# A change to a kernel

A Trainium2 kernel in raw Bass. Each change is traced through the code before it is run; then its result is given, and at the end why.

## The inputs

From the reference program:

~~~python
kernel_name = 'mk_adaln_attn_ffn_d2_seqx_r8_e5ac83'
~~~

The reference program's inputs, by name, type and shape:

~~~text
x: float32 [8, 128, 512]
itok_B_1_14: int32 [8]
itok_B_3_7: int32 [8]
itok_B_9_3973: int32 [8]
itok_Bx16_0_63: int32 [8, 16]
itok_B_207_1644: int32 [8]
L0_cond_weight: float32 [16, 512, 512]
L0_attn_Wq: float32 [512, 512]
L0_attn_Wk: float32 [512, 512]
L0_attn_Wv: float32 [512, 512]
L0_attn_Wo: float32 [512, 512]
L0_cond2_A: float32 [8, 512, 16]
L0_cond2_B: float32 [8, 16, 512]
L0_ffn_A_w: float32 [512, 512]
L0_ffn_B_w: float32 [512, 512]
L0_ffn_Wq_w: float32 [16, 512]
L0_ffn_keys: float32 [64, 16]
L1_cond_conv_w: float32 [1, 1, 5]
L1_attn_w_qkv: float32 [512, 6144]
L1_attn_w_o: float32 [4096, 512]
L1_cond2_Wq: float32 [4096, 512]
L1_cond2_Wk: float32 [1024, 512]
L1_cond2_Wv: float32 [1024, 512]
L1_cond2_Wo: float32 [512, 4096]
L1_cond2_q_norm_w: float32 [128]
L1_cond2_k_norm_w: float32 [128]
L1_cond2_k_cache: float32 [64, 32, 8, 128]
L1_cond2_v_cache: float32 [64, 32, 8, 128]
L1_ffn_gamma: float32 [512]
L1_ffn_beta: float32 [512]
L1_ffn_w1: float32 [512, 512]
L1_ffn_b1: float32 [512]
L1_ffn_w3: float32 [512, 512]
L1_ffn_b3: float32 [512]
~~~

## The kernel

This version passes the check below. Parts that the changes do not touch are left out, as marked.

~~~python
from contextlib import ExitStack
import numpy as np
import concourse.bass as bass
from concourse import mybir
ALU = mybir.AluOpType
ACT = mybir.ActivationFunctionType
AX = mybir.AxisListType.X
F32 = mybir.dt.float32
F32R = mybir.dt.float32r
BF16 = mybir.dt.bfloat16
I32 = mybir.dt.int32
P = 128
B = 8
D = 512
# ... lines 15 to 44 left out
NKEPT, NCONST0 = (max(b for _, b in _cols.values()) for _cols in (CONST_COLS, CONST0_COLS))
# ... lines 46 to 81 left out
    def link(self, ins, after=None):
# ... lines 83 to 93 left out
def build(nc, T):
    ctx = ExitStack()
    with ctx:
# ... lines 97 to 101 left out
        def bank(k, n=512, a=0):
            return PS[:, k, a:a + n]
        consts = sb("consts", [P, NKEPT])
        x_res = sb("x_res", [P, B, D])
        identb = sb("identb", [P, P], BF16)
# ... lines 107 to 256 left out
        def pe_layer0(pe, turn_gated, project_q_head, project_kv1, turn_k1, scores1, turn_probs1, weigh1, project_out1):
# ... lines 258 to 300 left out
            def scores(b, u):
# ... lines 302 to 322 left out
                for c in range(4):
                    for r in range(4):
                        rows = slice(32 * r, 32 * r + 32)
                        pe.matmul(heads(PS[32 * c:32 * c + 32, r, :], 4), identb[rows, rows],
# ... lines 327 to 569 left out
        def dve_layer0(dve, lo_of_gated, lo_of_weights1, lo_of_v1, softmax_max1, normalise1, lo_of_probs1, lo_of_o1, add1):
# ... lines 571 to 656 left out
            def masks():
# ... lines 658 to 664 left out
                dve.tensor_copy(identb[:], ident).then_inc(s_msk, 1)
# ... lines 666 to 1025 left out
        s_chp = sem("pool_chain")
# ... lines 1027 to 1153 left out
        s_dr, s_act, s_gelu = sem("linear1_read"), sem("gelu_input"), sem("gelu")
        s_ev, s_dq, s_fin = sem("linear2_scaled"), sem("linear2_dequantised"), sem("sequence_done")
        s_root, s_ctr = sem("row_roots"), sem("rows_centred")
        s_var, s_ln, s_fi = sem("variances"), sem("rows_normalised"), sem("quant_inputs_loaded")
        def hbank(k, half=0):
            return bank(k).bitcast(BF16)[:, half * D:(half + 1) * D]
        def sp_attentions(sp):
# ... lines 1161 to 1207 left out
            sp.dma_start(wT16.rearrange("p w t n -> p (w t n)"),
                         wT_kept.rearrange("p w t n -> p (w t n)")).then_inc(s_fi, 16)
            sp.dma_start(wrow.rearrange("p w n -> p (w n)"), step_kept.partition_broadcast(P)).then_inc(s_fi, 16)
            sp.wait_ge(a2_wol, GH * G)
            for w, (bias, ln) in enumerate((("b1", "gamma"), ("b3", "beta"))):
                sp.dma_start(lnrow[:, w, :], T[ln].partition_broadcast(P)).then_inc(s_fi, 16)
                sp.dma_start(brow[:, w, :], T[bias].partition_broadcast(P)).then_inc(s_fi, 16)
        wT16 = area(0, KT * D).bitcast(BF16).rearrange("p (w t n) -> p w t n", w=2, t=KT)
# ... lines 1216 to 1241 left out
        def pe_attentions(pe):
# ... lines 1243 to 1367 left out
            def turn_unit(n):
                pe.wait_ge(s_hq, n + 1)
                wait(pe, s_hTc, n)
                for k in range(KT):
                    mm = pe.transpose(hbank(7)[:, k * P:(k + 1) * P], unit_q16[n % 2][:, k * P:(k + 1) * P], identb[:])
# ... lines 1373 to 1480 left out
                for j, (a, e) in enumerate(PARTS):
                    mm = pe.matmul(bank(6), v[a], prT2[e][:, n % 3, :, :].rearrange("p h n -> p (h n)"),
                                   start=(c == 0 and j == 0), stop=(c == CHUNKS and j == 2))
                mm.then_inc(a2_pv, 1)
            def project_out(i):
                pe.wait_ge(a2_ol, i + 1)
                pe.wait_ge(a2_wol, GH * (i // B + 1))
                wait(pe, a2_acc, i)
                if i + 1 < ITEMS:
                    pe.wait_ge(a2_max, 4 * (i + 1) + 4)
                for h in range(GH):
                    for j, (a, c) in enumerate(PARTS):
                        mm = pe.matmul(bank(0), o2[a][:, h, :], w_out[c][:, h, :],
                                       start=(h == 0 and j == 0), stop=(h == GH - 1 and j == 2))
                mm.then_inc(a2_out, 1)
            def step(i):
                scores(i)
                if i + 1 < ITEMS:
                    project_kv(i + 1)
                    turn_cached_k(i + 1)
                if i >= 1:
                    project_out(i - 1)
                else:
                    project_out1(ITEMS - 1)
                if i + ITEMS - FROM_X < B:
                    turn_x(i + ITEMS - FROM_X)
                turn_probs(i, 0)
                turn_probs(i, 1)
                more = i + 2 < ITEMS
                if more:
                    project_q(i + 2, (0, 1))
                if i + 1 < ITEMS:
                    turn_q(i + 1)
                weigh(i, 0)
                turn_probs(i, 2)
                if more:
                    project_q(i + 2, (2,))
                weigh(i, 1)
                if i + 1 < ITEMS:
                    turn_k(i + 1)
                turn_probs(i, 3)
                turn_probs(i, 4)
                b = i - LAST
                if b >= 4:
                    turn_hidden(b - 4, 1, i)
                if more:
                    project_q(i + 2, (3,))
                if b >= 2:
                    turn_hidden(b - 2, 0, i)
                weigh(i, 2)
                if b >= 2:
                    linear(b - 2, 0, 0, i)
                if b >= 4:
                    linear(b - 4, 1, 2, i)
                weigh(i, 3)
                weigh(i, 4)
            def turn_hidden(b, w, i=None, bk=3):
                n = NTH[b, w]
                pe.wait_ge(s_hq, n + 1)
                if i is not None and i + 1 < ITEMS:
                    pe.wait_ge(a2_kcl, i + 2)
                else:
                    pe.wait_ge(a2_max, 4 * ITEMS)
                if i is None:
                    pe.wait_ge(s_hTc, NTH[b - 1, w] + 1)
                    if b == B - 1 and w == 0:
                        pe.wait_ge(a2_acc, ITEMS)
                    elif b == B - 1:
                        pe.wait_ge(s_dr, B - 1)
                for k in range(KT):
                    mm = pe.transpose(hbank(bk, w)[:, k * P:(k + 1) * P], h16[w][:, k * P:(k + 1) * P], identb[:])
                mm.then_inc(s_hT, 1)
            def linear(b, w, bk, i=None):
                pe.wait_ge(s_hTc, NTH[b, w] + 1)
                pe.wait_ge(s_fi, 16 * 6)
                if i is not None and w == 0:
                    pe.wait_ge(a2_acc, i)
                elif i is not None and i + 1 < ITEMS:
                    pe.wait_ge(a2_kTl, i + 2)
                for k in range(KT):
# ... lines 1561 to 1566 stand in the diff
                turn_hidden(6, 0, bk=1)
# ... lines 1568 to 1579 stand in the diff
                step1(i)
            for i in range(ITEMS):
                step(i)
            quantised_end()
        def dve_attentions(dve):
            ch = Chain(dve, s_ch2)
            hh = HD // 2
            def lo_of_gated(b):
                dve.wait_ge(a1_xh, b + 1)
                dve.tensor_tensor(x_lo[:, :, b, :], heads(bank(X_BANK[b]), KT), x_hi[:, :, b, :],
                                  ALU.subtract).then_inc(a1_xl, 1)
            def lo_of_weights1(g, part):
                if (g, part) == (1, 0):
                    dve.wait_ge(a1_wl, QPARTS)
                dve.wait_ge(a1_wh, QPARTS * g + part + 1)
                a, b = (part * P, part * P + P) if part < GH else (GH * HD, QKV)
                dve.tensor_tensor(w_qkv[1][:, :, a:b], stage_qkv[:, :, a:b], w_qkv[0][:, :, a:b],
                                  ALU.subtract).then_inc(a1_wl, 1)
            def lo_of_out_weights1(g, h):
                if (g, h) == (1, 0):
                    dve.wait_ge(a1_wol, GH)
                dve.wait_ge(a1_woh, GH * g + h + 1)
                dve.tensor_tensor(w_out[1][:, h, :], stage_out[:, h, :], w_out[0][:, h, :],
                                  ALU.subtract).then_inc(a1_wol, 1)
            def add_alibi1(i):
                g = i // B
                dve.wait_ge(s_alibi, 16 * (g * GH // ALIBI_PART + 1))
                dve.wait_ge(a1_sc, i + 1)
                ch.mark(dve.tensor_tensor(heads(pr1(i), GH), heads(bank(0), GH), alibi[:, g * GH:(g + 1) * GH, :],
                                          ALU.add))
            def row_max1(i):
                dve.wait_ge(ch.sem, ch.n)
                dve.tensor_reduce(nm1, heads(pr1(i), GH), AX, ALU.min).then_inc(a1_max, 1)
            def softmax_max1(i):
                add_alibi1(i)
                row_max1(i)
            def normalise1(i):
                dve.wait_ge(a1_ex, i + 1)
                ch.link(dve.reciprocal(ri1, rs1))
                dve.tensor_tensor(heads(pr1(i), GH), heads(pr1(i), GH), ri1.unsqueeze(2).broadcast_to([P, GH, P]),
                                  ALU.mult).then_inc(a1_n, 1)
            def add1(i):
                dve.wait_ge(a1_out, i + 1)
                dve.tensor_tensor(x_res[:, i % B, :], bank(0 if i == ITEMS - 1 else 5), x_res[:, i % B, :],
                                  ALU.add).then_inc(a1_acc, 1)
            def lo_of_v1(n):
                dve.wait_ge(a1_kvc, 2 * n + 2)
                dve.tensor_tensor(vo2[1][:, n % 2, :], bank(2, P, P), vo2[0][:, n % 2, :], ALU.subtract).then_inc(a1_vl, 1)
            def lo_of_probs1(i):
                dve.wait_ge(a1_pTh, i + 1)
                dve.tensor_tensor(prT2[1][:, i % 2, :, :].rearrange("p h n -> p (h n)"), bank(4),
                                  prT2[0][:, i % 2, :, :].rearrange("p h n -> p (h n)"), ALU.subtract).then_inc(a1_pTl, 1)
            def lo_of_o1(i):
                dve.wait_ge(a1_oh, i + 1)
                dve.tensor_tensor(o2[1][:].rearrange("p h n -> p (h n)"), bank(6),
                                  o2[0][:].rearrange("p h n -> p (h n)"), ALU.subtract).then_inc(a1_ol, 1)
            def step1(i):
                g, b = group_of(i)
                if i not in AHEAD:
                    softmax_max1(i)
                if i in UNIT_ITEM:
                    unit_steps(UNIT_ITEM.index(i))
                if i - 1 in UNIT_ITEM:
                    quantise_unit(UNIT_ITEM.index(i - 1))
                if i == ITEMS - 5:
                    lo_of_weights(0, 0)
                    lo_of_weights(0, 1)
                if i == ITEMS - 4:
                    lo_of_weights(0, 2)
                if i == ITEMS - 3:
                    lo_of_weights(0, 3)
                if i == ITEMS - 2:
                    dve.wait_ge(s_rope, 1)
                    spread_q(0)
                normalise1(i)
                if b == B - 2 and g < G - 1:
                    lo_of_weights1(g + 1, GH)
                if i >= FROM_X:
                    lo_of_x(i - FROM_X)
                if i == ITEMS - 2:
# ... lines 1660 to 1801 left out
            def step(i):
# ... lines 1803 to 1806 left out
                if q >= 4:
                    hidden_steps(q - 4, 1)
                if q >= 2:
                    hidden_steps(q - 2, 0)
# ... lines 1811 to 1854 left out
                        lo_of_out_weights(g, h)
                if new_weights:
                    lo_of_weights(g + 1, 4)
                if b == B - 3 and g < G - 1:
                    for part in range(3):
                        lo_of_weights(g + 1, part)
                if q >= 1:
                    centre(q - 1)
                    scale_rows(q - 1)
                if q >= 2:
                    dequantise1(q - 2, 0)
            def variance(b):
                if b == 0:
                    dve.wait_ge(a2_kv, LAST + 2)
                    ch.mark(dve.memset(magic[:, 0:1], MAGIC))
                    ch.mark(dve.memset(magic[:, 1:2], -MAGIC))
                dve.wait_ge(a2_acc, LAST + b + 1)
                ch.link(dve.bn_stats(stats[:, b, :], acc2[:, b, :]))
                ch.link(dve.bn_aggr(mv[:, b, :], stats[:, b, :]))
                dve.tensor_scalar(qvar[:, b:b + 1], mv[:, b, 1:2], EPS_LN, None, ALU.add).then_inc(s_var, 1)
            def centre(b):
                dve.wait_ge(s_var, b + 1)
                if b == 0:
                    dve.wait_ge(s_fi, 16 * 6)
                dve.scalar_tensor_tensor(out=acc2[:, b, :], in0=acc2[:, b, :], scalar=mv[:, b, 0:1], in1=lnrow[:, 0, :],
                                         op0=ALU.subtract, op1=ALU.mult).then_inc(s_ctr, 1)
            def hidden_steps(b, w):
                n = NTH[b, w] - UNITS_Q
                if w == 0:
                    dve.wait_ge(s_ln, b + 1)
                else:
                    dve.wait_ge(s_gelu, b + 1)
                row_steps(qstep[:, n:n + 1], qinv[:, n:n + 1], acc2[:, b, :])
            def to_steps(b, w):
                dve.wait_ge(s_qa, NTH[b, w] - UNITS_Q + 1)
                if b:
                    dve.wait_ge(s_hT, NTH[b - 1, w] + 1)
                dve.tensor_scalar(h16[w], acc2[:, b, :], MAGIC, None, ALU.subtract).then_inc(s_hq, 1)
            def quantise_hidden(b, w):
                n = NTH[b, w] - UNITS_Q
                dve.wait_ge(s_qs, NTH[b, w] + 1)
                ch.link(dve.tensor_scalar(acc2[:, b, :], acc2[:, b, :], qinv[:, n:n + 1], MAGIC, ALU.mult, ALU.add))
                dve.wait_ge(s_hT, NTH[b - 1, w] + 1)
                dve.wait_ge(s_hq, NTH[b, w])
                dve.tensor_scalar(h16[w], acc2[:, b, :], MAGIC, None, ALU.subtract).then_inc(s_hq, 1)
            def dequantise1(b, bk):
                n = NTH[b, 0] - UNITS_Q
                dve.wait_ge(s_lin[0], b + 1)
                dve.wait_ge(s_fi, 16 * 6)
                if b == B - 1:
                    dve.wait_ge(s_dr, b)
                dve.scalar_tensor_tensor(out=acc2[:, b, :], in0=bank(bk), scalar=qstep[:, n:n + 1], in1=wrow[:, 0, :],
                                         op0=ALU.mult, op1=ALU.mult).then_inc(s_dr, 1)
                if b == B - 1:
                    dve.wait_ge(s_act, b)
                    dve.wait_ge(s_dr, b + 1)
                    dve.tensor_tensor(acc2[:, b, :], acc2[:, b, :], brow[:, 0, :], ALU.add).then_inc(s_act, 1)
            def scale_rows(b):
                dve.wait_ge(s_root, b + 1)
                dve.wait_ge(s_ctr, b + 1)
                dve.scalar_tensor_tensor(out=acc2[:, b, :], in0=acc2[:, b, :], scalar=qrstd[:, b:b + 1],
                                         in1=lnrow[:, 1, :], op0=ALU.mult, op1=ALU.add).then_inc(s_ln, 1)
            def dequantise2(b, bk):
                n = NTH[b, 1] - UNITS_Q
                dve.wait_ge(s_lin[1], b + 1)
                dve.wait_ge(s_root, B)
                ch.link(dve.scalar_tensor_tensor(out=acc2[:, b, :], in0=bank(bk), scalar=qstep[:, n:n + 1],
                                                 in1=wrow[:, 1, :], op0=ALU.mult, op1=ALU.mult))
                dve.tensor_tensor(x_res[:, b, :], acc2[:, b, :], x_res[:, b, :], ALU.add).then_inc(s_fin, 1)
            def add_hidden(b):
                dve.wait_ge(s_dq, b + 1)
                dve.tensor_tensor(x_res[:, b, :], acc2[:, b, :], x_res[:, b, :], ALU.add).then_inc(s_fin, 1)
            def quantised_end():
                hidden_steps(4, 1)
                lo_of_o(ITEMS - 1)
                hidden_steps(6, 0)
                to_steps(4, 1)
                to_steps(6, 0)
                hidden_steps(5, 1)
                add_hidden(3)
# ... lines 1935 to 1948 stand in the diff
                dequantise2(6, 5)
                dequantise2(7, 7)
            dve_layer0(dve, lo_of_gated, lo_of_weights1, lo_of_v1, softmax_max1, normalise1, lo_of_probs1, lo_of_o1, add1)
            for i in range(GH, ITEMS):
                step1(i)
            dve.wait_ge(s_rope, 1)
            dve.wait_ge(a2_mask, 2 * B)
            for i in range(ITEMS):
                step(i)
            quantised_end()
        def act_attentions(act):
            def gate(b):
                act.wait_ge(s_g8, b + 1)
                if b == 0:
                    act.wait_ge(s_rot, 2 * B)
                    act.wait_ge(s_ang, 2)
                wait(act, a1_xT, b - 1)
                act.activation(hb[:, b % 2, :], x_res[:, b, :], ACT.Copy, scale=gate8[:, b:b + 1]).then_inc(a1_g, 1)
            def hi_of_gated(b):
                act.wait_ge(a1_xT, b + 1)
                act.activation(x_hi[:, :, b, :], heads(bank(X_BANK[b]), KT), ACT.Copy).then_inc(a1_xh, 1)
            def hi_of_weights1(g, part):
                act.wait_ge(a1_w, 16 * (g + 1))
                a, b = (part * P, part * P + P) if part < GH else (GH * HD, QKV)
                if g == 0:
                    act.wait_ge(s_qkv, 3 * B if part == GH else 3 * B - 2)
                elif part < GH:
                    act.wait_ge(a1_q, B * g - GH + part + 1)
                else:
                    act.wait_ge(a1_kv, B * g)
                act.activation(w_qkv[0][:, :, a:b], stage_qkv[:, :, a:b], ACT.Copy).then_inc(a1_wh, 1)
            def hi_of_out_weights1(g, h):
                act.wait_ge(a1_wo, 16 * (g + 1))
                if g:
                    act.wait_ge(a1_out, B * g)
                else:
                    act.wait_ge(s_out, B)
                act.activation(w_out[0][:, h, :], stage_out[:, h, :], ACT.Copy).then_inc(a1_woh, 1)
            def q_head_copy(n):
                u, r = unit_of(n)
                act.wait_ge(a1_q, n + 1)
                wait(act, a1_sc, GH * (u - 1))
                act.activation(qT1[u % 2][:, r, :, :].rearrange("p b n -> p (b n)"),
                               bank(HEAD_BANK[n] if n < 2 * GH else 1), ACT.Copy).then_inc(a1_qc, 1)
            def kv_copies1(n):
                act.wait_ge(a1_kv, n + 1)
                act.activation(kn1[:, n % 2, :], bank(2, P), ACT.Copy).then_inc(a1_kvc, 1)
                act.activation(vo2[0][:, n % 2, :], bank(2, P, P), ACT.Copy).then_inc(a1_kvc, 1)
            def kT_copy1(n):
                act.wait_ge(a1_kT, n + 1)
                act.activation(kT1[:, n % 2, :], bank(3, P), ACT.Copy, scale=-float(HD) ** -0.5).then_inc(a1_kTc, 1)
            def exps1(i):
                act.wait_ge(a1_max, i + 1)
                for h in range(GH):
                    op = act.activation(pr1(i)[:, h * P:(h + 1) * P], pr1(i)[:, h * P:(h + 1) * P], ACT.Exp,
                                        bias=nm1[:, h:h + 1], scale=-1.0, accum_out=rs1[:, h:h + 1])
                op.then_inc(a1_ex, 1)
            def hi_of_probs1(i):
                act.wait_ge(a1_pT, i + 1)
                act.activation(prT2[0][:, i % 2, :, :].rearrange("p h n -> p (h n)"), bank(4), ACT.Copy).then_inc(a1_pTh, 1)
            def hi_of_o1(i):
                act.wait_ge(a1_pv, i + 1)
                wait(act, a1_out, i)
                act.activation(o2[0][:].rearrange("p h n -> p (h n)"), bank(6), ACT.Copy).then_inc(a1_oh, 1)
            def step1(i):
                g, b = group_of(i)
                if i == ITEMS - 5:
                    hi_of_weights(0, 0)
                    hi_of_weights(0, 1)
                if i == ITEMS - 4:
                    hi_of_weights(0, 2)
                if i == ITEMS - 3:
                    hi_of_weights(0, 3)
                if i == ITEMS - 1:
                    k_squares(0)
                exps1(i)
                if i >= FROM_X:
                    hi_of_x(i - FROM_X)
                if i + 1 < ITEMS:
                    kv_copies1(i + 1)
# ... lines 2029 to 2137 left out
            def step(i):
# ... lines 2139 to 2144 left out
                q = i - LAST
                if q >= 4:
                    scale_hidden(q - 4, 1)
                for h in range(GH):
                    exp(i, h)
                if more:
                    k_squares(i + 1)
                    hi_of_own_v(i + 1)
                normalise(i, 2)
                normalise(i, 3)
                if q >= 2:
                    scale_hidden(q - 2, 0)
                if more:
                    hi_of_cached_k(i + 1)
                if i + ITEMS - FROM_X < B:
                    hi_of_x(i + ITEMS - FROM_X)
                hi_of_probs(i, 0)
                hi_of_probs(i, 1)
                if more:
                    hi_of_q(i + 1)
                if new_out:
                    hi_of_out_weights(g, 0)
                hi_of_probs(i, 2)
                if new_out:
                    hi_of_out_weights(g, 1)
                if new_weights:
                    hi_of_weights(g + 1, 3)
                if more:
                    hi_of_own_k(i + 1)
                hi_of_probs(i, 3)
                hi_of_probs(i, 4)
                if new_out:
                    hi_of_out_weights(g, 2)
                    hi_of_out_weights(g, 3)
                if new_weights:
                    hi_of_weights(g + 1, 4)
                if b == B - 3 and g < G - 1:
                    for part in range(3):
                        hi_of_weights(g + 1, part)
                if q >= 4:
                    hidden_copy(q - 4, 1, upto=NTH[q - 2, 0] + 1)
                if q >= 2:
                    hidden_copy(q - 2, 0)
                if q >= 3:
                    gelu(q - 3)
                if after:
                    q_squares(i + 2)
                if q >= 4:
                    scale_linear2(q - 4, 2)
                if q >= 3 and more:
                    act.activation(idle, qinv[:, 0:1], ACT.Exp)
            def scale_hidden(b, w):
                n = NTH[b, w] - UNITS_Q
                act.wait_ge(s_qs, NTH[b, w] + 1)
                act.activation(acc2[:, b, :], acc2[:, b, :], ACT.Identity, bias=magic[:, 0:1],
                               scale=qinv[:, n:n + 1]).then_inc(s_qa, 1)
            def to_bf16_6():
                b, w = 6, 1
                act.wait_ge(s_qa, NTH[7, 0] - UNITS_Q + 1)
                act.wait_ge(s_hT, NTH[b - 1, w] + 1)
                act.wait_ge(s_hq, NTH[b, w])
                act.activation(h16[w], acc2[:, b, :], ACT.Identity, bias=magic[:, 1:2]).then_inc(s_hq, 1)
            def hidden_copy(b, w, bk=3, upto=0):
                act.wait_ge(s_hT, max(NTH[b, w] + 1, upto))
                if b:
                    act.wait_ge(s_lin[w], b)
                act.activation(hT16[w], hbank(bk, w), ACT.Copy).then_inc(s_hTc, 1)
            def gelu(b):
                act.wait_ge(s_act, b + 1)
                act.activation(acc2[:, b, :], acc2[:, b, :], ACT.Gelu).then_inc(s_gelu, 1)
            def scale_linear2(b, bk):
                n = NTH[b, 1] - UNITS_Q
                act.wait_ge(s_lin[1], b + 1)
                act.activation(acc2[:, b, :], bank(bk), ACT.Copy, scale=qstep[:, n:n + 1]).then_inc(s_ev, 1)
            def quantised_end():
                hi_of_o(ITEMS - 1)
                scale_hidden(4, 1)
                scale_hidden(6, 0)
                gelu(5)
                hidden_copy(4, 1)
# ... lines 2225 to 2236 stand in the diff
            for i in range(GH, ITEMS):
                step1(i)
            for i in range(ITEMS):
                step(i)
            quantised_end()
        def pool_paged(pool):
            ch = Chain(pool, s_chp, counted["pool"])
            def load_keys(n):
                g, b = group_of(n)
                wait(pool, a2_kcT, n)
                for c in range(CHUNKS):
                    pool.indirect_dma_start(out=kcache[:, c, :], out_offset=None, in_=T["kcache"],
                                            in_offset=bass.IndirectOffsetOnAxis(ap=rows[:, g, b, c:c + 1], axis=0)
                                            ).then_inc(a2_kg, 16)
            def load_values(n, cs=range(CHUNKS)):
                g, b = group_of(n)
                wait(pool, a2_vcl, n)
                for c in cs:
                    pool.indirect_dma_start(out=vcache[:, c, :], out_offset=None, in_=T["vcache"],
                                            in_offset=bass.IndirectOffsetOnAxis(ap=rows[:, g, b, c:c + 1], axis=0)
                                            ).then_inc(a2_vg, 16)
            def lo_of_cached_v(n):
                pool.wait_ge(a2_vch, n + 1)
                pool.tensor_tensor(vc2[1][:].rearrange("p c d -> p (c d)"), vcache[:].rearrange("p c d -> p (c d)"),
                                   vc2[0][:].rearrange("p c d -> p (c d)"), ALU.subtract).then_inc(a2_vcl, 1)
            def factors(n):
                pool.wait_ge(a2_sqq, n + 1)
                pool.wait_ge(a2_sqk, n + 1)
                wait(pool, a2_kr, n)
                ch.link(pool.tensor_tensor(rtm[:, 0:5], ssq[:, 0:5], halves[:, 0:5], ALU.add))
                pool.tensor_tensor(rs5[:, 0:5], rtm[:, 0:5], halves[:, 8:13], ALU.pow).then_inc(a2_root, 1)
            def root(b):
                pool.wait_ge(s_var, b + 1)
                pool.tensor_tensor(qrstd[:, b:b + 1], qvar[:, b:b + 1], halves[:, 8:9], ALU.pow).then_inc(s_root, 1)
            def add_bias1(b):
# ... lines 2272 to 2279 stand in the diff
                pool.wait_ge(s_ev, b + 1)
                pool.tensor_tensor(rows, rows, wrow[:, 1, :], ALU.mult).then_inc(s_dq, 1)
            pool.wait_ge(a1_acc, ITEMS - B)
            load_keys(0)
            pool.wait_ge(a1_sc, ITEMS)
            load_values(0, (0, 1))
            factors(0)
            load_values(0, (2, 3))
            load_keys(1)
            for i in range(ITEMS):
                lo_of_cached_v(i)
                if i + 1 < ITEMS:
                    load_values(i + 1)
                    factors(i + 1)
                if i + 2 < ITEMS:
                    load_keys(i + 2)
                q = i - LAST
                if q >= 1:
                    root(q - 1)
                if q >= 2:
# ... lines 2300 to 2308 stand in the diff
            for b in range(0, B):
                sp.wait_ge(s_fin, b + 1)
                sp.dma_start(T["out"][bass.ds(b, 1), :, :].rearrange("b s d -> s b d"),
                             x_res[:, bass.ds(b, 1), :]).then_inc(s_store, 16)
            sp.wait_ge(s_store, 16 * B)
        block = ctx.enter_context(nc.Block())
        @block.sync
        def _(sp):
            sp_layer0(sp)
            sp_attentions(sp)
            sp_store(sp)
        @block.tensor
        def _(pe):
            pe_attentions(pe)
        @block.vector
        def _(dve):
            dve_attentions(dve)
        @block.scalar
        def _(act):
            act_attentions(act)
        @block.gpsimd
        def _(pool):
            pool_tables(pool)
            pool_masks(pool)
            pool_paged(pool)
def kernel(**inputs):
    import concourse.bacc as bacc
    from concourse.bass_utils import run_bass_kernel_spmd
    arrays = layout({k: np.asarray(v) for k, v in inputs.items()})
    nc = bacc.Bacc("TRN2", target_bir_lowering=False, num_devices=1)
    T = {k: nc.dram_tensor(f"in_{k}", a.shape, mybir.dt.from_np(a.dtype), kind="ExternalInput").ap()
         for k, a in arrays.items()}
    T["out"] = nc.dram_tensor("out_x", (B, P, D), F32, kind="ExternalOutput").ap()
    build(nc, T)
    r = run_bass_kernel_spmd(nc, [{f"in_{k}": a for k, a in arrays.items()}], core_ids=[0])
    return r.results[0]["out_x"]
def layout(a):
    c = np.ascontiguousarray
    tiles = lambda w: w.reshape(KT, P, -1)
    def grouped(q, k, v):
        q, k, v = q.reshape(KT, P, G, GH * HD), k.reshape(KT, P, G, HD), v.reshape(KT, P, G, HD)
        return c(np.concatenate([q, k, v], 3).transpose(2, 1, 0, 3))
    wqkv = a["L1_attn_w_qkv"]
    nq, nk = G * GH * HD, G * HD
    out = {
        "consts": shape_constants(),
        "alibi": alibi_constants(),
        "x": a["x"],
        "xT": c(a["x"].transpose(0, 2, 1)),
        "ids1": a["itok_B_1_14"],
        "ids2": a["itok_B_3_7"],
        "gate_len": a["itok_B_9_3973"],
        "cache_len": a["itok_B_207_1644"],
        "pages": c(a["itok_Bx16_0_63"].reshape(B, CHUNKS, 4).transpose(2, 0, 1).reshape(4, B * CHUNKS)),
        "wcT": c(a["L0_cond_weight"].transpose(0, 2, 1)),
        "wq0": c(a["L0_attn_Wq"].T), "wk0": c(a["L0_attn_Wk"].T), "wv0": c(a["L0_attn_Wv"].T),
        "wo0": c(a["L0_attn_Wo"].T),
        "loraA": c(a["L0_cond2_A"].transpose(1, 0, 2).reshape(D, NAD * R0)),
        "loraB": c(a["L0_cond2_B"].transpose(2, 0, 1).reshape(D, NAD * R0)),
        "ffnA": c(a["L0_ffn_A_w"].T), "ffnB": c(a["L0_ffn_B_w"].T),
        "routerq": a["L0_ffn_Wq_w"], "routerk": c(a["L0_ffn_keys"].T),
        "conv": a["L1_cond_conv_w"].reshape(TAPS),
        "wqkv1": grouped(wqkv[:, :nq], wqkv[:, nq:nq + nk], wqkv[:, nq + nk:]),
        "wo1": c(a["L1_attn_w_o"].reshape(G, GH, P, D).transpose(0, 2, 1, 3)),
        "wqkv2": grouped(a["L1_cond2_Wq"].T, a["L1_cond2_Wk"].T, a["L1_cond2_Wv"].T),
        "wo2": c(a["L1_cond2_Wo"].T.reshape(G, GH, P, D).transpose(0, 2, 1, 3)),
        "qnorm": a["L1_cond2_q_norm_w"], "knorm": a["L1_cond2_k_norm_w"],
        "kcache": a["L1_cond2_k_cache"].reshape(-1, HD), "vcache": a["L1_cond2_v_cache"].reshape(-1, HD),
        "gamma": a["L1_ffn_gamma"], "beta": a["L1_ffn_beta"],
        "w1": a["L1_ffn_w1"], "b1": a["L1_ffn_b1"], "w3": a["L1_ffn_w3"], "b3": a["L1_ffn_b3"],
    }
    return out
~~~

## The check

Each version is built for the chip and then run in the instruction-level simulator with its race detector on. The run must end, and the outputs must be finite and agree with the reference within bounds. A version can fail by a data race, a semaphore race, a deadlock, NaN or inf, wrong values, a read of memory that it has not written, or a refusal by the build. The simulator fills memory that was never written with NaN and refuses most reads of bytes that still belong to an earlier tile. The race detector takes semaphore waits and drains, with what follows from them, as order. Queue order serves between TensorE's matmuls and transposes, except in the row-tile case below; on another engine it does not order a compute instruction's write after an earlier compute instruction's read, whatever the distance. It also counts as data races, when nothing orders them, two engines on one PSUM bank and 32-partition quadrant, reads included; two matmuls from different row tiles of one tiling mode into one bank and quadrant; and two Pool instructions in which different Q7 cores both read or both write the same 16 partitions, the cores being counted from each operand's start partition. A wait on an engine's compute instruction covers its earlier compute instructions. Most reads of SBUF or PSUM bytes last written under another tensor's name are refused, padding included.

## Change 1, to the kernel above

~~~diff
--- before.py
+++ after.py
@@ -1561,6 +1561,9 @@
                     mm = pe.matmul(bank(bk), hT16[w][:, k * P:(k + 1) * P], wT16[:, w, k, :],
                                    start=(k == 0), stop=(k == KT - 1))
                 mm.then_inc(s_lin[w], 1)
+            def stay_warm(n):
+                for _ in range(n):
+                    pe.matmul(bank(6), identb[:], wT16[:, 0, 0, :], start=True, stop=True)
             def quantised_end():
                 project_out(ITEMS - 1)
                 turn_hidden(4, 1)
@@ -1568,12 +1571,19 @@
                 linear(6, 0, 7)
                 linear(4, 1, 2)
                 turn_hidden(5, 1)
+                stay_warm(2)
                 linear(5, 1, 4)
+                stay_warm(4)
                 turn_hidden(7, 0, bk=1)
+                stay_warm(2)
                 linear(7, 0, 0)
+                stay_warm(5)
                 turn_hidden(6, 1)
+                stay_warm(2)
                 linear(6, 1, 5)
+                stay_warm(4)
                 turn_hidden(7, 1)
+                stay_warm(2)
                 linear(7, 1, 7)
             pe_layer0(pe, turn_gated, project_q_head, project_kv1, turn_k1, scores1, turn_probs1, weigh1, project_out1)
             for i in range(GH, ITEMS):
@@ -1935,14 +1945,14 @@
                 add(ITEMS - 1)
                 variance(7)
                 to_steps(5, 1)
+                dequantise1(6, 7)
                 centre(7)
                 scale_rows(7)
                 hidden_steps(7, 0)
                 quantise_hidden(7, 0)
-                dequantise1(6, 7)
+                hidden_steps(6, 1)
                 dequantise2(4, 2)
                 dequantise1(7, 0)
-                hidden_steps(6, 1)
                 hidden_steps(7, 1)
                 quantise_hidden(7, 1)
                 dequantise2(5, 4)
@@ -2225,12 +2235,12 @@
                 hidden_copy(6, 0, 1)
                 scale_hidden(5, 1)
                 hidden_copy(5, 1)
+                gelu(6)
                 hidden_copy(7, 0, 1)
-                gelu(6)
-                gelu(7)
                 scale_hidden(6, 1)
                 to_bf16_6()
                 hidden_copy(6, 1)
+                gelu(7)
                 hidden_copy(7, 1)
             act_layer0(act, gate, hi_of_gated, hi_of_weights1, hi_of_out_weights1, kv_copies1, q_head_copy, kT_copy1, exps1,
                        hi_of_probs1, hi_of_o1)
@@ -2272,8 +2282,6 @@
                 pool.wait_ge(s_dr, b + 1)
                 pool.tensor_tensor(acc2[:, b, :], acc2[:, b, :], brow[:, 0, :], ALU.add).then_inc(s_act, 1)
             def bias_residual(b):
-                if b == 0:
-                    pool.wait_ge(s_fi, 16 * 6)
                 ch.mark(pool.tensor_tensor(x_res[:, b, :], x_res[:, b, :], brow[:, 1, :], ALU.add))
             def dequantise2(b):
                 rows = acc2[:, b, :]
@@ -2300,9 +2308,13 @@
                     add_bias1(q - 2)
                 if q >= 4:
                     dequantise2(q - 4)
-                if q >= 1:
+                if q == 1:
+                    pool.wait_ge(s_fi, 16 * 6)
+                    bias_residual(7)
+                if 1 <= q < 7:
                     bias_residual(q - 1)
-            bias_residual(7)
+                if q == 6:
+                    bias_residual(6)
             root(7)
             add_bias1(6)
         def sp_store(sp):
~~~

### Trace

1. Hunks in order.
 - PE, definition: `stay_warm(n)` issues n matmuls into `bank(6)` from `identb[:]` and `wT16[:, 0, 0, :]`, with no wait and no increment.
 - PE `quantised_end`: eight `stay_warm` calls, counts 2,4,2,5,2,4,2 plus the first 2 where placed, between `turn_hidden` and `linear`; bank 6 only.
 - DVE `quantised_end`: `dequantise1(6, 7)` moves before `centre(7)`; `hidden_steps(6, 1)` moves before `dequantise2(4, 2)`. Touches `acc2`, bank 7, `s_dr`, `s_qs`.
 - ACT `quantised_end`: `gelu(6)` moves before `hidden_copy(7, 0, 1)`; `gelu(7)` moves after `hidden_copy(6, 1)`. Touches `acc2`, `s_act`, `s_gelu`.
 - Pool `bias_residual`: loses its `s_fi` wait.
 - Pool loop: the wait goes to q == 1; rows 7 and 6 of `x_res` are biased inside the loop instead of row 7 after it.
 Correction to the count: the diff shows seven `stay_warm` calls, with 2,4,2,5,2,4,2.

2. `stay_warm` operands. `identb` is [128,128] bf16. `wT16` is `area(0, KT * D)` bitcast to bf16 and split w=2, t=KT, so one [w, t] slice is D = 512 wide. The output is 512 fp32, one 2 KiB bank, which the Trainium skill gives as the limit for one matmul. Both operands are bf16 in SBUF, K = 128, and the form is that of the matmul in `linear` with another stationary. Legal.

3. Who writes those bytes first? `identb` comes from `dve.tensor_copy(identb[:], ident)` and the PE has already transposed with it, for instance in `turn_hidden(5, 1)` directly before. `wT16` arrives by DMA on `s_fi`; `linear(6, 0, 7)` comes earlier on the PE and does `pe.wait_ge(s_fi, 16 * 6)`. Six transfers (wT16, wrow, two lnrow, two brow) give 96, so the wait means all landed. Closed.

4. Does bank 6 still have a reader? The last `weigh` group filled it; `hi_of_o(ITEMS - 1)` on ACT and `lo_of_o(ITEMS - 1)` on DVE read it. The PE's `project_out(ITEMS - 1)` waits `a2_ol` to ITEMS, and reads both `o2[0]` and `o2[1]`. The body of this `lo_of_o` is left out, but the layer-1 twin waits for the high copy and increments after its own bank-6 read; `project_out` has only `a2_ol` to protect its read of `o2[0]`, so the second must do likewise. All later banks are 1 and 3 (turns) and 7, 2, 4, 0, 5, 7 (linear). No later reader of 6 is printed. Between the dummies themselves only TensorE writes, full-array tiles, which queue order serves. `start=True` clears bits in bank 6 alone, where no group is open. Closed.

5. Do the dummies disturb a semaphore? They carry none. `mm.then_inc(s_hT, 1)` and `mm.then_inc(s_lin[w], 1)` stay on their own instructions.

6. Order of the hidden sequence. `s_qs`, `s_hq`, `s_hT`, `s_hTc` are counted by `NTH`. DVE `hidden_steps` after the change: (4,1), (6,0), (5,1), (7,0), (6,1), (7,1); before the change the same relative order. PE turns and ACT copies follow that order too. `s_qa` comes from (4,1), (6,0), (5,1), (6,1), so `to_bf16_6` waiting `NTH[7, 0] - UNITS_Q + 1` still means the (6,1) scaling. Counts hold.

7. `dequantise1(6, 7)` early: can DVE stick there? It waits `s_lin[0] >= 7`, from `linear(6, 0, 7)`. That needs `hidden_copy(6, 0, 1)`, which sits on ACT after `gelu(5)` (needs `s_act >= 6`, from `s_dr >= 6` in the last DVE step) and `hidden_copy(4, 1)`. The PE needs `to_steps(4, 1)` and `to_steps(6, 0)`, both earlier on DVE. Nothing there needs `centre(7)`. No cycle.

8. Does it overwrite `acc2[:, 6, :]` under a reader? `to_steps(6, 0)` read it on the same engine, and DVE order does not cover a write after a read. The path is to_steps's `s_hq`, PE turn `s_hT`, ACT `s_hTc`, PE `s_lin[0]`, then this wait. Ordered. `qstep` of (6,0) was written before the same chain. `s_dr` becomes 7.

9. `gelu(6)` early: it needs `s_act >= 7`, from `add_bias1(6)` on Pool, behind `root(7)` (`s_var >= 8`, from `variance(7)`) and `s_dr >= 7` (step 7). `variance(7)` precedes `dequantise1(6, 7)` on DVE; `to_steps(5, 1)` between them needs `scale_hidden(5, 1)`, which precedes `gelu(6)` on ACT. No cycle. `s_gelu` goes to 7.

10. Tail walk. DVE `centre(7)`, `scale_rows(7)` (`s_root >= 8`), `hidden_steps(7, 0)`, `quantise_hidden(7, 0)` need no later ACT work. PE turns (7,0) after `a2_acc >= ITEMS`; ACT copies it once `s_lin[0] >= 7`. DVE `hidden_steps(6, 1)` waits `s_gelu >= 7`, satisfied by ACT before it waits for the (7,0) turn. ACT `scale_hidden(6, 1)` and `to_bf16_6` follow (`s_hq >= NTH[6, 1]` from the (7,0) write). PE runs `linear(7, 0, 0)`, then turn (6,1); ACT copies it with `s_lin[1] >= 6`, from `linear(5, 1, 4)`. DVE `dequantise1(7, 0)` waits `s_lin[0] >= 8`, `s_dr >= 7`, then `s_act >= 7`, and makes `s_act` 8. ACT `gelu(7)` follows; `hidden_steps(7, 1)` waits `s_gelu >= 8`; `quantise_hidden(7, 1)` waits `s_hT >= NTH[6, 1] + 1` and `s_hq >= NTH[7, 1]`. PE turn (7,1) waits `s_hTc` of (6,1) and `s_dr >= 7`. Every wait has an earlier producer; no deadlock.

11. Is scratch in `row_steps` (left out) reused unsafely by (6,1) directly after (7,0)? `quantise_hidden(7, 0)` waits `s_qs >= NTH[7, 0] + 1`, after the (7,0) steps, and a wait on a compute instruction covers earlier compute instructions of that engine. Closed for what is printed. Its input `acc2[:, 6, :]` is final through `s_gelu`.

12. Two engines increment `s_act`: DVE's last increment follows its own wait for 7, so Pool's seventh is ordered before it. No ambiguous count.

13. Pool bias trips. q = 1: `root(0)`, wait 96, rows 7 and 0. q = 2..5: rows 1..4. q = 6: rows 5 and 6. q = 7: none. Rows 0..7 once each. The first read of `brow` by Pool still follows the wait, since `add_bias1` starts at q = 2. The wait stands at the same trip as before, so no new cycle.

14. Is row 7 biased while something still needs the plain `x_res[:, 7, :]`? The turns of x end with `i + ITEMS - FROM_X < B`, and `add1` belongs to the previous attention. At q = 1 Pool has passed `root(0)`, hence `s_var >= 1`, hence `a2_acc >= LAST + 1`: every item of earlier groups is finished, and with it the turn of row 7. Row 6 at q = 6 is behind `s_var >= 6`. The body of `add` is left out; were it to read `x_res` in the last group, rows 6 and 7 would lose their order. No printed line on another engine needs the plain `x_res` there: `variance` and `centre` read `acc2`, and the final adds want the biased rows. This cannot be settled further.

15. Do the final adds see the bias? `add_hidden(b)` for b ≤ 3 waits `s_dq >= b + 1`, from Pool trip q = b + 4, after bias of row b at q = b + 1. DVE `dequantise2(4..7)` waits `s_root >= B`, from `root(7)`, which follows all eight biases. Each waited Pool compute instruction covers Pool's earlier compute instructions. `ch.mark` is still called eight times and counted in issue order.

16. Weighing. The riskiest new access is the early write of `x_res[:, 7, :]`, closed on earlier groups by `pool.wait_ge(s_var, b + 1)` in `root(0)` and on the consumer by `dve.wait_ge(s_root, B)`. Bank 6 is closed by `pe.wait_ge(a2_ol, i + 1)`. No fault is found; the remaining doubt is the unseen `add`. The forecast is that the version passes.

Verdict before the run: it passes the check (chance of passing: 88 in 100).

### Result

The version passed the check. It also gave the right result on a Trainium2 chip.

## Why change 1 passed

A near version failed with a data race:

~~~text
RaceCondition: Single-core race (core 0)
READ(arena) without proper synchronization with prior op WRITE(arena) that updates quant_inputs_loaded to 96, but this READ only waited on quant_inputs_loaded >= 0. The prior op is SDMA packets on HWDGE queue of SP (qSPDynamicHW) engines 0,1,2,3,4,5,6,7,8,9,10,11,12,13,14,15 (#96 on engine 0).
Prior Instruction I-312 :  SP DMACopy out=[dt.float32@arena_set+3584:[[30560, 128], [1, 512]]] in=[dt.float32@in_b3_set:[[0, 128], [1, 512]]] queue=qSPDynamicHW mode=Copy oob_is_err=True cce_op=AluOpType.bypass single_packet=False ant_dge_precooked=True  update:S[quant_inputs_loaded]+=16
[cut]
~~~

From that version to this one:

~~~diff
--- before.py
+++ after.py
@@ -2283,6 +2283,4 @@
                 pool.tensor_tensor(acc2[:, b, :], acc2[:, b, :], brow[:, 0, :], ALU.add).then_inc(s_act, 1)
             def bias_residual(b):
-                if b == 0:
-                    pool.wait_ge(s_fi, 16 * 6)
                 ch.mark(pool.tensor_tensor(x_res[:, b, :], x_res[:, b, :], brow[:, 1, :], ALU.add))
             def dequantise2(b):
@@ -2312,4 +2310,5 @@
                     dequantise2(q - 4)
                 if q == 1:
+                    pool.wait_ge(s_fi, 16 * 6)
                     bias_residual(7)
                 if 1 <= q < 7:
~~~

The easiest place to break was the first Pool read of `brow[:, 1, :]`. In this version `bias_residual(7)` runs before `bias_residual(0)` in the q == 1 trip, so a wait tied to `b == 0` would come after that read. The line that keeps it right is `pool.wait_ge(s_fi, 16 * 6)`, directly before `bias_residual(7)`. Six DMAs of 16 make 96, so the last of them, the `b3` load into `brow`, has landed; by the Trainium skill only the full increment means that the data is there. No earlier Pool read of `brow` is printed: `add_bias1` starts at q == 2.

The near version kept the wait inside `if b == 0:`. Its message names the `in_b3` DMA, I-312, which updates `quant_inputs_loaded` to 96, and a READ that waited only on `>= 0`. The reader is cut off; it is likely the Pool add in `bias_residual(7)`. The two differing places are exactly the conditional wait and the wait moved ahead of row 7. The deciding rule comes from the check: semaphore waits and drains are what count as order, and no printed Pool wait before that call covers `s_fi`.

The other changes hold as printed: the `stay_warm` writes to bank 6 follow `project_out(ITEMS - 1)`, and `gelu(6)` is issued before `hidden_steps(6, 1)` needs it.

The trace in hindsight. Step 13 decided it: it puts the wait before rows 7 and 0 at q == 1 and finds `add_bias1` starting at q == 2. Step 16 ranks the `x_res` write as riskiest; the near run shows that the `brow` read was the place that failed. Step 1 is false in "eight `stay_warm` calls"; there are seven, 2, 4, 2, 5, 2, 4, 2, which it corrects itself. Step 4 inferred the left-out `lo_of_o`, step 6 used the left-out `NTH`, step 11 the left-out `row_steps`, and step 14 left `add` open. The pass shows that the simulator found no race there in this version; the chip run reports only a right result.

To carry over. When the first call of a helper changes to another index, check that a wait guarded by `if b == 0:` inside it still precedes the first read it was meant to protect.
